# A change to a kernel

A Trainium2 kernel in raw Bass. Each change is traced through the code before it is run; then its result is given, and at the end why.

## The inputs

The reference program's inputs, by name, type and shape:

~~~text
L0_attn_x: float32 [16, 512, 128]
L0_attn_qkv_w: float32 [384, 128]
L0_attn_qkv_b: float32 [384]
L0_attn_proj_w: float32 [128, 128]
L0_attn_proj_b: float32 [128]
L0_ffn_router_w: float32 [160, 128]
L0_ffn_expert_bias: float32 [160]
L0_ffn_w_gate: float32 [160, 64, 128]
L0_ffn_w_down: float32 [160, 128, 64]
L0_ffn_w_gate_shared: float32 [64, 128]
L0_ffn_w_down_shared: float32 [128, 64]
L0_c: float32 [16, 128]
L0_wmod: float32 [128, 768]
~~~

## The kernel

This version passes the check below. Parts that the changes do not touch are left out, as marked.

~~~python
from contextlib import ExitStack
import concourse.bass as bass
import concourse.mybir as mybir
from concourse.alu_op_type import AluOpType as ALU
F32, BF16, I32, U32 = mybir.dt.float32, mybir.dt.bfloat16, mybir.dt.int32, mybir.dt.uint32
ACT = mybir.ActivationFunctionType
AX = mybir.AxisListType
P = 128
NB, S, D = 16, 512, 128
NT = S // P
# ... lines 11 to 17 stand in the diff
NGRP1, NGRP = NPAGE1 // GRP, NPAGE // GRP
PCOL1 = -(-LATE * SPAN // P)
PCOL = PCOL1 - (-(NB - LATE) * SPAN // P)
SLOTS = 8
MAXROW = 48
Q_RUNS = ((0, (0, 0, 0)), (3, (1, 1)), (5, (2,)))
K_RUNS = ((0, (0, 1, 2)), (3, (0, 1)), (5, (0,)))
EPS = 1e-5
SCALE = 1.0 / HD ** 0.5
NEG = -3.0e38
WROW = INTER + D
PACK = GRP * INTER + GRP * D // 2
TAKEN = float(2 ** 18)
# ... lines 31 to 38 stand in the diff
    def done(self, ins, name):
        assert self.names[self.k % len(self.names)] == name, (name, self.names[self.k % len(self.names)])
        self.k += 1
        ins.then_inc(self.sem, 1)
    def wait(self, eng, name, n):
        wait(eng, self.sem, n * len(self.names) + self.names.index(name) + 1)
def wait(eng, sem, value):
    if value > 0:
        eng.wait_ge(sem, value)
def merge(*streams):
    timed = []
    for order, (steps, start, end, *lag) in enumerate(streams):
        share = (end - start) / len(steps)
        for k, step in enumerate(steps):
            for j, (name, f) in enumerate(step.items()):
                at = start + share * (k + 0.5 + j * (lag[0] if lag else 0.9) / max(len(step) - 1, 1))
                timed.append((at, order, k, j, {name: f}))
    return [t[-1] for t in sorted(timed, key=lambda t: t[:4])]
def run(eng_name, eng, steps):
    for step in steps:
        if eng_name in step:
            step[eng_name](eng)
def build(nc, x, wts, brow, wexp, wpack, wds, const, constb, restb, out):
    with ExitStack() as ctx:
# ... lines 63 to 66 left out
        qd = nc.dram_tensor("q_stacks", (NB, 2, 64, 8 * S), BF16, kind="Internal").ap()
        kd = nc.dram_tensor("k_stacks", (NB, 2, 64, 8 * S), BF16, kind="Internal").ap()
        pages = nc.dram_tensor("pages", (NPAGE * P, D), F32, kind="Internal").ap()
        results = nc.dram_tensor("results", (NPAGE * P, D), F32, kind="Internal").ap()
# ... lines 71 to 76 left out
        at = 0
        for name, width in (("wq", D), ("wqr", D), ("wk", D), ("wkr", D), ("wv", D), ("wp", D), ("rw", NE),
                            ("wmod", 6 * D), ("cT", NB), ("wgs", INTER), ("bq", 1), ("bqr", 1), ("bk", 1),
# ... lines 80 to 88 left out
        ident = c_all[:, 2 * S:2 * S + P]
# ... lines 90 to 94 left out
        shelf = sb("shelf", [P, 10, S], BF16)
        part = {"q": shelf[:, 0:3, :], "k": shelf[:, 3:6, :]}
        masked, rest_rows = shelf[:, 6:8, :], shelf[:, 8:10, :]
        work = sb("work", [P, 6, S])
# ... lines 99 to 111 left out
        qm = sb("qm", [P, 2, 2, S], BF16)
        km = sb("km", [P, 2, 2, S], BF16)
# ... lines 114 to 167 left out
        MX, ST, PV, MA, MB = bank[0:2], bank[2:5], bank[5], bank[6], bank[7]
        s_w, s_const, s_x, s_zero, s_set, s_zfill, s_rest = (
            sem(n) for n in ("s_w", "s_const", "s_x", "s_zero", "s_set", "s_zfill", "s_rest"))
# ... lines 171 to 173 left out
        pre_g = Events(sem("pre_g"), ["rstd", "q_rest", "q_3", "k_rest", "k_3"])
        pre_a = Events(sem("pre_a"), ["hT", "q_1", "q_2", "k_1", "v", "k_2"])
        pre_p = Events(sem("pre_p"), ["T", "q_a", "q_b", "k_a", "k_b", "v"])
        s_store = {"q": sem("s_store_q"), "k": sem("s_store_k")}
        s_mxp, s_mxd = sem("s_mxp"), sem("s_mxd")
# ... lines 179 to 191 left out
        post_g = Events(sem("post_g"), ["rstd", "hit", "four", "two", "wts"])
        s_scat = sem("s_scat")
# ... lines 194 to 200 left out
        def plain_rows(e, n):
            for w, d in enumerate((qd, kd)):
                e.dma_start(d[bass.ds(n, 1), :, MAXROW:64].rearrange("o a r (g t) -> (r g) (o a) t", t=S),
                            rest_rows[:, w:w + 1, :].broadcast_to([P, 2, S])).then_inc(s_rest, 16)
# ... lines 205 to 285 left out
        ZG = 4
# ... lines 287 to 294 left out
        def clear(e, z):
            dst = pages[bass.ds(z * (ZG * GRP * P), ZG * GRP * P), :].rearrange("(b p r) c -> p b (r c)", b=ZG, p=P)
            src = free_rows[:, :, :].rearrange("p (o r) c -> p o (r c)", o=1).broadcast_to([P, ZG, GRP * D])
            e.dma_start(dst, src).then_inc(s_zfill, 16)
# ... lines 299 to 306 left out
        def pre(n):
            steps = []
            def ln(e):
                if n in X_DONE:
                    e.wait_ge(s_x, X_DONE[n])
                pre_p.wait(e, "T", n - 1)
# ... lines 313 to 327 left out
            def norm(e, half):
                if half == 0:
                    pre_g.wait(e, "rstd", n)
                    pre_p.wait(e, "T", n - 1)
# ... lines 332 to 336 left out
            def tr(e):
                pre_d.wait(e, "xn", n)
                wait(e, s_fina, n - 1)
                if n == 0:
                    e.wait_ge(s_const, 80)
                else:
                    pre_a.wait(e, "v", n - 1)
                for t in range(NT):
                    last = e.transpose(MA[:, t * P:(t + 1) * P], xn[:, t, :], ident)
                pre_p.done(last, "T")
            def modulate(e):
                pre_p.wait(e, "T", n)
# ... lines 349 to 354 left out
            for w, prev in (("q", None), ("k", "q")):
                def proj_a(e, w=w, prev=prev):
                    if prev is None:
                        pre_a.wait(e, "hT", n)
# ... lines 359 to 361 left out
                def rope_a(e, w=w):
                    pre_p.wait(e, w + "_a", n)
# ... lines 364 to 370 left out
                def rope_b(e, w=w):
                    pre_p.wait(e, w + "_b", n)
                    pre_d.done(e.scalar_tensor_tensor(out=rot_b[:, :], in0=MA[:, :], scalar=col["b" + w + "r"],
                                                      in1=sinT, op0=ALU.add, op1=ALU.mult), w + "_b")
                def turned(e, w=w):
                    pre_d.wait(e, w + "_b", n)
                    pre_g.wait(e, "k_rest" if w == "q" else "q_rest", n - 1 if w == "q" else n)
                    pre_d.done(e.tensor_tensor(full[:, :], rot_a[:, :], rot_b[:, :], ALU.add), w)
                def part1(e, w=w):
                    pre_d.wait(e, w, n)
                    wait(e, s_store[w], 16 * 6 * n)
                    pre_a.done(e.activation(part[w][:, 0, :], full[:, :], ACT.Identity), w + "_1")
                def rest1(e, w=w):
                    pre_a.wait(e, w + "_1", n)
                    pre_g.wait(e, "k_3" if w == "q" else "q_3", n - 1 if w == "q" else n)
                    pre_g.done(e.tensor_tensor(rest[:, :], full[:, :], part[w][:, 0, :], ALU.subtract),
                               w + "_rest")
                def part2(e, w=w):
                    pre_g.wait(e, w + "_rest", n)
                    pre_a.done(e.activation(part[w][:, 1, :], rest[:, :], ACT.Identity), w + "_2")
                def part3(e, w=w):
                    pre_a.wait(e, w + "_2", n)
                    pre_g.done(e.tensor_tensor(part[w][:, 2, :], rest[:, :], part[w][:, 1, :], ALU.subtract),
                               w + "_3")
                def store(e, w=w):
                    pre_g.wait(e, w + "_3", n)
                    stacks = (qd if w == "q" else kd)[bass.ds(n, 1)].rearrange("o a r (g t) -> (o a) r g t", t=S)
                    for first, parts in (Q_RUNS if w == "q" else K_RUNS):
                        m = len(parts)
                        for par in range(2):
                            dst = stacks[par, first * 8:(first + m) * 8].rearrange("(s r) g t -> (r g) s t", s=m)
                            src = part[w][par * 64:(par + 1) * 64, parts[0]:parts[0] + (1 if w == "q" else m), :]
                            e.dma_start(dst, src.broadcast_to([64, m, S]) if w == "q" and m > 1 else src) \
                             .then_inc(s_store[w], 16)
# ... lines 405 to 415 left out
            def v_keep(e):
                pre_p.wait(e, "v", n)
# ... lines 418 to 422 left out
        UNITS = 10
# ... lines 424 to 429 left out
        def max_loads(n, quads):
            def load(e, c):
                if c == 0:
                    wait(e, s_rest, 32 * (n + 1))
                for w in "qk":
                    wait(e, s_store[w], 16 * 6 * (n + 1))
                wait(e, s_mxp, n * 4 * UNITS + (c - 1) * UNITS)
                e.dma_start(qm[:, c % 2, :, :].rearrange("p h t -> p (h t)"), stack(qd, n, c)).then_inc(s_ldm[c], 16)
                e.dma_start(km[:, c % 2, :, :].rearrange("p h t -> p (h t)"), stack(kd, n, c)).then_inc(s_ldm[c], 16)
            return [{"sp": lambda e, c=c: load(e, c)} for c in quads]
        def max_unit(n, g):
            c, u = divmod(g, UNITS)
            par = 1 - u % 2
            rows_ = slice(64 * par, 64 * par + 64)
            pieces = unit_half(u, MAX_PIECES)
            def begin(e):
                if u == 0:
                    e.wait_ge(s_ldm[c], 32 * (n + 1))
                wait(e, s_mxd, n * 4 * UNITS + g - 1)
# ... lines 449 to 454 left out
            def reduce(e):
                e.wait_ge(s_mxp, n * 4 * UNITS + g + 1)
# ... lines 457 to 463 left out
                last.then_inc(s_mxd, 1)
            return begin, product, len(pieces), reduce
        def max_end(n):
            def split(e):
                flat = rmax[:, :, :, :].rearrange("p a h i -> p (a h i)")
                e.wait_ge(s_mxd, (n + 1) * 4 * UNITS)
# ... lines 470 to 480 left out
            def turn(e):
                fin_d.wait(e, "m3", n)
                pre_a.wait(e, "v", min(n + 1, NB - 1))
# ... lines 484 to 486 left out
            def keep(e):
                e.wait_ge(s_finp, n + 1)
                wait(e, s_mstore, 32 * n)
                e.activation(rmax_T[:, :], ma_b[0:64, 0:3 * P], ACT.Identity).then_inc(s_fina, 1)
            def store(e):
                wait(e, s_fina, n + 1)
                for par in range(2):
                    dst = qd[bass.ds(n, 1), par].rearrange("o r t -> (o r) t")[MAXROW:MAXROW + 3, :]
                    e.dma_start(dst.rearrange("r (g t) -> g r t", t=P),
                                rmax_T[32 * par:32 * par + 32, :].rearrange("g (r t) -> g r t", t=P)) \
                     .then_inc(s_mstore, 16)
# ... lines 498 to 504 left out
        def exp_loads(n, quads):
            def load(e, c):
                wait(e, s_mstore, 32 * (n + 1))
                wait(e, s_exp, n * 4 * UNITS + (c - 1) * UNITS)
# ... lines 509 to 511 left out
        def exp_unit(n, g):
            c, u = divmod(g, UNITS)
            par = u % 2
# ... lines 515 to 517 left out
            def begin(e):
                if u == 0:
                    e.wait_ge(s_lde[c], 32 * (n + 1))
                wait(e, s_exa, n * 4 * UNITS + g - prev + 1)
# ... lines 522 to 541 left out
            def expo(e):
                e.wait_ge(s_exp, n * 4 * UNITS + g + 1)
# ... lines 544 to 558 left out
        def attend(q):
            n, c = divmod(q, 4)
            def vx(e):
# ... lines 562 to 564 left out
                pre_a.wait(e, "v", n)
                e.activation(v_ext[:, :, 4 * c:4 * c + 4, 0:HD],
                             vh[:, bass.ds(n, 1), :].rearrange("p o (t h d) -> p (o t) h d", t=NT, d=HD)
                             [:, :, 4 * c:4 * c + 4, :], ACT.Identity).then_inc(s_vx, 1)
            def product(e, j):
                e.wait_ge(s_exa, n * 4 * UNITS + c * UNITS + (6, 8, 10, 8)[j])
# ... lines 571 to 580 left out
            def take(e):
                e.wait_ge(s_pv, 4 * n + c + 1)
                wait(e, s_ot, 4 * n + c - 1)
                e.activation(oT[:, c % 2, :], PV[:, :], ACT.Identity).then_inc(s_ov, 1)
# ... lines 585 to 636 left out
        def scatter(e, n, t, k):
# ... lines 638 to 644 left out
            ).then_inc(s_scat, 16)
# ... lines 646 to 652 left out
        def post(n):
# ... lines 654 to 669 left out
            def gate(e):
                P_.wait(e, "proj", n)
                A_.done(e.activation(att, MB[:, :], ACT.Identity, bias=ga_bp[:, bass.ds(n, 1)],
                                     scale=mcol(2, n)), "att")
# ... lines 674 to 841 left out
            for half in range(2):
                def rank(e, half=half):
# ... lines 844 to 847 left out
                    for k in range(2):
                        dst = MB[:, k * NE:(k + 1) * NE]
# ... lines 850 to 884 left out
            def back_keep(e):
                P_.wait(e, "h2", n)
                wait(e, s_scat, 16 * NT * TOPK * n)
                A_.done(e.activation(h2[:, :, :], MB[:, :].rearrange("p (t d) -> p t d", d=D), ACT.Identity), "h2")
            steps.append({"pe": back, "act": back_keep})
            def keep(e):
                D_.wait(e, "pos1", n)
                wait(e, s_scat, 16 * NT * TOPK * n)
# ... lines 893 to 895 left out
                D_.done(e.scalar_tensor_tensor(out=sg[:, :, :], in0=sg[:, :, :], scalar=2.5,
                    in1=sg_sum[:, :].rearrange("p (t o) -> p t o", o=1).broadcast_to([P, NT, TOPK]),
# ... lines 898 to 902 left out
            def same(e):
# ... lines 904 to 909 left out
                G_.done(e.tensor_tensor(flat[:, :, 0:2], flat[:, :, 0:2], flat[:, :, 2:4], ALU.add), "two")
                G_.wait(e, "two", n)
# ... lines 912 to 915 left out
        def scatters(n):
            return [{"pool": lambda e, t=t, k=k: scatter(e, n, t, k)} for t in range(NT) for k in range(TOPK)]
        def paced(steps, i, start, end):
            def step(e, f, at):
                pairs, part = divmod(int(4 * UNITS * at) - 2, 2)
                if pairs >= 0 and (part == 1 or i + 1 >= NB):
                    wait(e, s_exp, 4 * UNITS * i - UNITS + 2 * (pairs + 1))
                elif pairs >= 0:
                    e.wait_ge(s_mxp, 4 * UNITS * (i + 1) + 2 * (pairs + 1))
                f(e)
            share = (end - start) / len(steps)
            return [{"pool": lambda e, f=st["pool"], at=start + share * (k + 0.5): step(e, f, at)}
                    for k, st in enumerate(steps)], start, end
# ... lines 929 to 932 left out
        gb_half = [t[:, :, :, :].rearrange("p a h t -> p (a h t)").bitcast(F32).rearrange("p (n d) -> p n d", d=D)
                   for t in (qm, km)]
        def gb(n):
            return gb_half[n // 8][:, n % 8, :]
        def gate_step(q):
# ... lines 938 to 943 stand in the diff
                for a in range(4):
                    last = e.tensor_scalar(diag4[:, a, :], ident, mod[:, 5, 4 * q + a:4 * q + a + 1], None, ALU.mult)
                last.then_inc(s_gbd, 1)
            def mm(e):
                if q == 0:
                    e.wait_ge(s_fina, NB)
                else:
                    e.wait_ge(s_gba, q)
                e.wait_ge(s_gbd, q + 2)
                e.matmul(MA[:, :], ones_sq, hT[:, :], start=True, stop=True).then_inc(s_gbp, 1)
# ... lines 954 to 959 stand in the diff
                             ACT.Identity).then_inc(s_gba, 1)
            return {"dve": dg, "pe": mm, "act": take}
        hs = [rot_a, rot_b]
        wds_g = [full[:, 0:D], full[:, D:2 * D]]
        SH_UP, SH_DOWN = bank[5], [bank[6], bank[5]]
        def shared():
            up_steps, down_steps = [], []
            for m in range(NB // 2):
# ... lines 968 to 979 left out
                def act(e, m=m, b=b):
                    e.wait_ge(s_shu, m + 1)
                    wait(e, s_shd, m - 1)
                    e.activation(hs[b][:, :], SH_UP[:, :], ACT.Silu).then_inc(s_sha, 1)
# ... lines 984 to 992 left out
                def down(e, m=m, b=b):
                    e.wait_ge(s_sha, m + 1)
                    e.wait_ge(s_shw, m + 1)
                    for t in range(NT):
                        for half in range(2):
                            rows_ = slice(64 * half, 64 * half + 64)
                            last = e.matmul(SH_DOWN[half][:, t * D:(t + 1) * D], hs[b][rows_, t * P:(t + 1) * P],
                                            wds_g[b][rows_, :], start=True, stop=True)
                    last.then_inc(s_shd, 1)
                def add(e, m=m, b=b):
                    e.wait_ge(s_shd, m + 1)
                    for half in range(2):
                        e.tensor_tensor(seq(2 * m + half), seq(2 * m + half),
                                        SH_DOWN[half][:, :].rearrange("p (t d) -> p t d", d=D), ALU.add) \
                         .then_inc(s_shx, 1)
                up_steps.append({"pe": up, "act": act, "dve": scale})
                down_steps.append({"pe": down, "dve": add})
            return [st for m in range(NB // 2) for st in (up_steps[m], down_steps[m])]
        HALF, SHARE, AHEAD1 = 17, 18, 8
        def turn_a(i):
            streams = []
            if i >= -1:
                streams.append((core(i), 0.0, 0.98, 0.95))
            if 0 <= i < NB:
                _, end_turn, end_keep, end_store = max_end(i)
                streams.append(([{"pe": end_turn, "act": end_keep, "sp": end_store}], 0.015, 0.015))
                streams.append((exp_loads(i, (0,)), 0.03, 0.03))
                streams.append((exp_loads(i, (1,)), 0.28, 0.28))
                streams.append((exp_loads(i, (2,)), 0.53, 0.53))
                streams.append((exp_loads(i, (3,)), 0.78, 0.78))
            if -1 <= i <= 1:
                streams.append((first_clears()[(ZSET, 6, 9)[i + 1]:(6, 9, Z0)[i + 1]], (0.5, 0.45, 0.1)[i + 1], (0.6, 0.9, 0.35)[i + 1]))
            if -1 <= i <= 2 and i != 1:
                streams.append((x_loads(*((2, 4), (4, 9), None, (9, NB))[i + 1]), 0.4, 0.5))
            if 1 <= i <= LATE:
                streams.append((clears(i), 0.4, 0.75))
            if -2 < i < NB - 2:
                streams.append(([{"sp": lambda e: plain_rows(e, i + 2)}], 0.05, 0.05))
            if i == -2:
                streams.append((pre(0)[3:], 0.0, 0.52, 0.6))
                streams.append((max_loads(0, (0, 1)), 0.54, 0.56))
                streams.append((pre(1)[:AHEAD1], 0.57, 1.0, 0.6))
            elif i == -1:
                streams.append((pre(1)[AHEAD1:], 0.0, 0.28, 0.6))
                streams.append((max_loads(1, (0,)), 0.86, 0.86))
                streams.append((max_loads(1, (1,)), 0.98, 0.98))
            elif i < NB - 2:
# ... lines 1040 to 1047 stand in the diff
                streams.append((post(i - 1)[:HALF], 0.53, 0.98, 0.6))
            if i >= 3:
                streams.append(paced(scatters(i - 3)[SHARE:], i, 0.0, 0.4))
            if i >= 2:
                streams.append(paced(scatters(i - 2)[:SHARE], i, 0.52, 0.98))
            return merge(*streams)
# ... lines 1054 to 1056 left out
        ends_bc = shelf[:, :, :].rearrange("p a t -> p (a t)").bitcast(F32)
        arena = prob[:, :, :].rearrange("p a b -> p (a b)")
        HALFD = DEEP // 2
        BASE = [UNITS * S * h for h in range(2)]
        w_flat = [arena[:, BASE[g // HALFD] + g % HALFD * GRP * WROW:][:, 0:GRP * WROW] for g in range(DEEP)]
        w_in = [w.rearrange("p (j w) -> p j w", j=GRP) for w in w_flat]
        x_flat = [arena[:, BASE[g // HALFD] + HALFD * GRP * WROW + g % HALFD * GRP * D:][:, 0:GRP * D] for g in range(DEEP)]
        x_in = [x_.rearrange("p (q c) -> p q c", q=GRP) for x_ in x_flat]
        x_T = [qe[:, i, :, :].rearrange("p h t -> p (h t)").bitcast(F32) for i in range(2)]
        h_g = [ke[:, 0, i, :].bitcast(F32) for i in range(2)]
        y_sb = v_ext[:, :, :, :].rearrange("p t h d -> p (t h d)").rearrange("p (g j d) -> p g j d", g=4, j=GRP)
        y8 = vh[:, :, :].rearrange("p n t -> p (n t)").rearrange("p (i k d) -> p i k d", i=TILES, k=TOPK)
        o_sb = oT[:, :, :].rearrange("p a t -> p (a t)").rearrange("p (i d) -> p i d", d=D)
        s_wl = [sem(f"s_wl{g}") for g in range(DEEP)]
        s_xl = [sem(f"s_xl{g}") for g in range(DEEP)]
        s_ys = [sem(f"s_ys{g}") for g in range(4)]
        s_T, s_XT, s_G, s_H, s_Y, s_YD, s_YA = (sem(n) for n in ("s_T", "s_XT", "s_G", "s_H", "s_Y", "s_YD", "s_YA"))
        LAST = NB - 1
        SETS = ((0, LATE, 0, PCOL1), (LATE, NB, PCOL1, PCOL))
        TABDONE = [2 * (last - first) + 2 for _, _, first, last in SETS]
        def table(k):
            n0, n1, c0, c1 = SETS[k]
            ends, done = ends_bc[:, n0 * NE:n1 * NE], s_tabd[k]
            if k == 0:
                ends_junk, last_junk = work[:, 3:6, :], work[:, 2, :]
            else:
                ends_junk, last_junk = work[:, 0:1, :], work[:, 1, :]
            ends_junk = ends_junk.rearrange("p a t -> p (a t)").bitcast(BF16)[:, 0:(n1 - n0) * NE]
            last_junk = last_junk.bitcast(BF16).rearrange("p (c n) -> p c n", n=2 * NB)[:, :, 0:n1 - n0]
            def load(e):
                if k == 0:
                    e.wait_ge(s_mxd, NB * 4 * UNITS)
# ... lines 1089 to 1094 stand in the diff
                e.dma_start(ends, ends_d[0, n0 * NE:n1 * NE].partition_broadcast(P)).then_inc(s_tab[k], 16)
            def count(e, c):
                if c == c0:
                    e.wait_ge(s_tab[k], 16)
# ... lines 1099 to 1104 stand in the diff
                e.tensor_scalar(ends_junk, ends, page_no[:, c:c + 1], 0.0, ALU.is_le, ALU.add,
                                accum_out=small[:, 0, c:c + 1]).then_inc(done, 1)
                e.tensor_scalar(last_junk[:, c - c0, :], ends.rearrange("p (n k) -> p n k", k=NE)[:, :, NE - 1],
                                page_no[:, c:c + 1], 0.0, ALU.is_le, ALU.add,
                                accum_out=small[:, 1, c:c + 1]).then_inc(done, 1)
            def expert(e):
                e.wait_ge(done, 2 * (c1 - c0))
                e.scalar_tensor_tensor(out=small[:, 2, c0:c1], in0=small[:, 1, c0:c1], scalar=-float(NE),
                                       in1=small[:, 0, c0:c1], op0=ALU.mult, op1=ALU.add).then_inc(done, 1)
                e.wait_ge(done, 2 * (c1 - c0) + 1)
                e.tensor_scalar(table_i[:, c0:c1], small[:, 2, c0:c1], float(P), float((NE - 1) * P), ALU.mult, ALU.min) \
                 .then_inc(done, 1)
            def store(e):
                e.wait_ge(done, TABDONE[k])
                e.dma_start(table_d[c0 * P:c1 * P].rearrange("(c p) -> p c", p=P), table_i[:, c0:c1],
                            allow_slow_non_contiguous=True).then_inc(s_tab[k], 16)
            return [{"sp": load}] + [{"dve": lambda e, c=c: count(e, c)} for c in range(c0, c1)] \
                + [{"dve": expert, "sp": store}]
        def table_in(e, k):
            n0, n1, c0, _ = SETS[k]
            e.wait_ge(s_tab[k], 32)
# ... lines 1126 to 1132 stand in the diff
            return bank[6:8] if G > EARLY and G % 2 else bank[3:5]
        def same_banks(G):
            return G - 1 if G <= EARLY else G - 2
        def b_rows(d, G):
            return d[bass.ds(G * GRP * P, GRP * P), :].rearrange("(p q) d -> p (q d)", q=GRP)
        def entry(G):
# ... lines 1139 to 1151 stand in the diff
            at = entry(4 * k)
            if at is not None:
                _, wrow = nc.values_load_multi_w_load_instructions(
                    tab[0:1, bass.ds(at, 4 * GRP)], engines=[mybir.EngineType.SP],
                    min_val=0, max_val=(NE - 1) * P,
                    skip_runtime_bounds_check_because="every entry is a count, at least 0, and cut at the last expert")
# ... lines 1158 to 1164 stand in the diff
                    e.dma_start(w_flat[G % DEEP][:, 0:PACK], wpack[first:first + P, :]).then_inc(s_wl[G % DEEP], 16)
                else:
# ... lines 1167 to 1173 stand in the diff
            if G == NGRP1:
                e.wait_ge(s_scat, 16 * NT * TOPK * NB)
            e.dma_start(x_flat[G % DEEP], b_rows(pages, G)) \
             .then_inc(s_xl[G % DEEP], 16)
        def y_store(e, G):
# ... lines 1179 to 1190 stand in the diff
                                       x_in[G % DEEP][:, q, :], ident)
                last.then_inc(s_T, 1)
            def xt(e):
                e.wait_ge(s_T, G + 1)
                wait(e, s_G, G - 1)
                if G < SWITCH:
                    e.tensor_copy(x_T[G % 2], TX[G % 2][:, :]).then_inc(s_XT, 1)
                else:
                    e.wait_ge(s_XT, G)
                    e.activation(x_T[G % 2], TX[G % 2][:, :], ACT.Identity).then_inc(s_XT, 1)
            def gate(e, G=G - 1):
                e.wait_ge(s_XT, G + 1)
                e.wait_ge(s_wl[G % DEEP], weights_in(G))
                if G == EARLY + 1:
                    e.wait_ge(s_shx, NB)
                else:
                    wait(e, s_H, same_banks(G) + 1)
                for j in range(GRP):
                    half = 64 * (j % 2)
                    last = e.matmul(gt(G)[half:half + 64, (j // 2) * P:(j // 2 + 1) * P],
                                    w_gate(G, j), x_T[G % 2][:, j * P:(j + 1) * P],
                                    start=True, stop=True)
                last.then_inc(s_G, 1)
            def silu(e, G=G - 1):
                e.wait_ge(s_G, G + 1)
                wait(e, s_Y, G - 1)
                e.activation(h_g[G % 2], gt(G)[:, 0:2 * P], ACT.Silu).then_inc(s_H, 1)
            def down(e, G=G - 2):
                e.wait_ge(s_H, G + 1)
                if G == EARLY + 1:
                    e.wait_ge(s_shx, NB)
                    post_a.wait(e, "h2", LAST)
                else:
                    wait(e, s_YD, same_banks(G) + 1)
                    wait(e, s_YA, same_banks(G) + 1)
                for j in range(GRP):
                    half = 64 * (j % 2)
                    last = e.matmul(yp(G)[j % 2][:, (j // 2) * D:(j // 2 + 1) * D],
                                    h_g[G % 2][half:half + 64, (j // 2) * P:(j // 2 + 1) * P],
                                    w_down(G, j), start=True, stop=True)
                last.then_inc(s_Y, 1)
            def y_out(e, par, s_mine, G=G - 2):
                e.wait_ge(s_Y, G + 1)
                wait(e, s_ys[G % 4], 16 * (G // 4))
                dst = y_sb[:, G % 4, par::2, :]
                src = yp(G)[par][:, 0:2 * D].rearrange("p (j d) -> p j d", d=D)
                if par == 0 and G < SWITCH:
                    e.tensor_copy(dst, src).then_inc(s_mine, 1)
# ... lines 1239 to 1255 stand in the diff
        s_gt = [sem(f"s_gt{i}") for i in range(TILES)]
        s_o = [sem(f"s_o{i}") for i in range(TILES)]
        sum_d = Events(sem("sum_d"), ["mul", "sum", "gate", "fin"])
        def gathers(e, n):
            ready = (NE // GRP if n < LATE else 2 * NE // GRP) // 4 + SPAN // GRP // 4 * (n + 1)
            if n == 0:
                e.wait_ge(s_pos, 5)
            for g in range(4):
                e.wait_ge(s_ys[g], 16 * ready)
            for t in range(NT):
# ... lines 1266 to 1269 left out
                for k in range(TOPK):
                    if k % 2 == 0:
                        e.wait_ge(s_Y, min(NGRP, NE // GRP + (T * TOPK + k) // 3))
                    e.indirect_dma_start(
                        out=y8[:, i, k, :], out_offset=None, in_=results[0:ready * 4 * GRP * P, :],
                        in_offset=bass.IndirectOffsetOnAxis(ap=pos_all[:, n, t * TOPK + k:t * TOPK + k + 1], axis=0),
                    ).then_inc(s_gt[i], 16)
        def combine(e, T):
            n, t, i = T // NT, T % NT, T % TILES
            weights = wts_all[:, bass.ds(n, 1), t * TOPK:(t + 1) * TOPK].rearrange("p o (k c) -> p (o k) c", c=1)
            e.wait_ge(s_gt[i], 16 * TOPK * (T // TILES + 1))
            sum_d.done(e.tensor_tensor(y8[:, i, :, :], y8[:, i, :, :], weights.broadcast_to([P, TOPK, D]), ALU.mult), "mul")
# ... lines 1282 to 1285 left out
            sum_d.done(e.tensor_tensor(o_sb[:, i, :], o_sb[:, i, :], gb(n), ALU.mult), "gate")
            sum_d.wait(e, "gate", T)
# ... lines 1288 to 1293 left out
        def spread_rows(e):
            t = [buf.rearrange("p (n k) -> p n k", k=NT * TOPK).bitcast(I32)
                 for buf in (work[:, 0, :], work[:, 1, :], work[:, 2, :])]
# ... lines 1297 to 1301 left out
            e.wait_ge(s_pos, 3)
            e.tensor_tensor(t[0], t[0], t[1], ALU.add).then_inc(s_pos, 1)
            e.wait_ge(s_pos, 4)
            e.tensor_tensor(p_, t[0], t[2], ALU.add).then_inc(s_pos, 1)
        def experts(e, name):
# ... lines 1307 to 1325 stand in the diff
                    b_load(e, k)
                    while PUTS + 13 * stored // 4 < 4 * (k + 1) and stored < NB * NT:
                        put(e, stored)
                        stored += 1
                for T in range(stored, NB * NT):
# ... lines 1331 to 1336 left out
            if name in ("pe", "dve", "act"):
                for G in range(FIRST, NGRP + 3):
                    run(name, e, [b_step(G)])
                    if G in shared_at:
                        run(name, e, shared_at[G])
                    if G == SPREAD and name == "dve":
                        post_g.wait(e, "wts", LAST)
                        spread_rows(e)
                    if G == SWITCH + 2:
                        run(name, e, table(1) if name == "dve" else [])
# ... lines 1347 to 1349 left out
        def beside(steps, first):
            def step(e, f, groups):
                wait(e, s_T, groups)
                f(e)
            return [{"pool": lambda e, f=st["pool"], g=first + 13 * k // len(steps): step(e, f, g)}
# ... lines 1355 to 1366 stand in the diff
                run(name, e, setup[:2] + pre(0)[:1] + setup[2:4] + [pre(0)[1], norm] + setup[4:6] + [turned] + setup[6:])
                for i in range(-2, NB):
                    run(name, e, turn_a(i))
                run(name, e, tail())
                experts(e, name)
            return f
        block = ctx.enter_context(nc.Block())
        block.sync(program("sp"))
# ... lines 1375 to 1378 left out
def kernel(L0_attn_x, L0_attn_qkv_w, L0_attn_qkv_b, L0_attn_proj_w, L0_attn_proj_b, L0_ffn_router_w,
# ... lines 1380 to 1387 left out
    h2, par, d = np.arange(8), np.arange(2), np.arange(HD)
    order = ((2 * h2[None, None, :] + par[:, None, None]) * HD + d[None, :, None]).reshape(-1)
    turned = ((2 * h2[None, None, :] + par[:, None, None]) * HD + ((d + HD // 2) % HD)[None, :, None]).reshape(-1)
    wq, wk, wv = qkv_w[0:D], qkv_w[D:2 * D], qkv_w[2 * D:3 * D]
    bq, bk, bv = qkv_b[0:D], qkv_b[D:2 * D], qkv_b[2 * D:3 * D]
# ... lines 1393 to 1397 left out
    wexp = np.concatenate([wg, np.concatenate([wd, wd], axis=1)], axis=2).reshape(NE * P, WROW)
    gates = wg.reshape(NE // GRP, GRP, P, INTER).transpose(0, 2, 1, 3).reshape(NE * P // GRP, GRP * INTER)
    downs = wd.reshape(NE // GRP, GRP // 2, P, D).transpose(0, 2, 1, 3).reshape(NE * P // GRP, GRP * D // 2)
    wpack = np.concatenate([gates, downs], axis=1)
# ... lines 1402 to 1413 left out
    at = np.arange(S)
# ... lines 1415 to 1430 left out
~~~

## The check

Each version is built for the chip and then run in the instruction-level simulator with its race detector on. The run must end, and the outputs must be finite and agree with the reference within bounds. A version can fail by a data race, a semaphore race, a deadlock, NaN or inf, wrong values, a read of memory that it has not written, or a refusal by the build. The simulator fills memory that was never written with NaN and refuses most reads of bytes that still belong to an earlier tile. The race detector takes semaphore waits and drains, with what follows from them, as order. Queue order serves between TensorE's matmuls and transposes, except in the row-tile case below; on another engine it does not order a compute instruction's write after an earlier compute instruction's read, whatever the distance. It also counts as data races, when nothing orders them, two engines on one PSUM bank and 32-partition quadrant, reads included; two matmuls from different row tiles of one tiling mode into one bank and quadrant; and two Pool instructions in which different Q7 cores both read or both write the same 16 partitions, the cores being counted from each operand's start partition. A wait on an engine's compute instruction covers its earlier compute instructions. Most reads of SBUF or PSUM bytes last written under another tensor's name are refused, padding included.

## Change 1, to the kernel above

~~~diff
--- before.py
+++ after.py
@@ -11,7 +11,7 @@
 H, HD = 16, 8
 NE, TOPK, INTER = 160, 8, 64
 GRP = 4
-LATE = 14
+LATE = 12
 SPAN = S * TOPK // P
 NPAGE1 = NE + LATE * SPAN
 NPAGE = 2 * NE + NB * SPAN
@@ -31,8 +31,9 @@
 TILES = 8
 DEEP = 8
 AHEAD = 4
-SWITCH = 56
-PUTS = 64
+SOON = 16
+SWITCH = 70
+PUTS = 80
 class Events:
     def __init__(self, sem, names):
         self.sem, self.names, self.k = sem, names, 0
@@ -938,6 +939,7 @@
             def dg(e):
                 if q == 0:
                     pre_p.wait(e, "v", NB - 1)
+                    e.wait_ge(s_Y, SOON)
                     e.memset(ones_sq, 1.0).then_inc(s_gbd, 1)
                 else:
                     e.wait_ge(s_gbp, q)
@@ -954,6 +956,7 @@
             def take(e):
                 if q == 0:
                     e.wait_ge(s_mxp, NB * 4 * UNITS)
+                    e.wait_ge(s_T, SOON)
                 e.wait_ge(s_gbp, q + 1)
                 half, at = divmod(4 * q, 8)
                 e.activation(gb_half[half][:, at:at + 4, :].rearrange("p a d -> p (a d)"), MA[:, :],
@@ -1040,8 +1043,7 @@
                 streams.append((pre(i + 2), 0.02, 0.84, 0.6))
                 streams.append((max_loads(i + 2, (0, 1)), 0.87, 0.92))
             if i == NB - 1:
-                streams.append(([gate_step(q) for q in range(4)], 0.05, 0.6))
-                streams.append((table(0), 0.55, 0.9))
+                streams.append((soon(), 0.0, 0.98, 0.6))
             if i >= 2:
                 streams.append((post(i - 2)[HALF:], 0.0, 0.46, 0.6))
             if i >= 1:
@@ -1089,6 +1091,7 @@
                     e.wait_ge(s_rest, 32 * NB)
                     for w in "qk":
                         e.wait_ge(s_store[w], 16 * 6 * NB)
+                    e.wait_ge(s_Y, SOON)
                 else:
                     ends_store(e, NB - 1)
                 e.wait_ge(s_ends, 16 * n1)
@@ -1099,6 +1102,8 @@
                     if k == 0:
                         pre_a.wait(e, "k_2", NB - 1)
                         pre_g.wait(e, "k_3", NB - 1)
+                        for g in range(4):
+                            e.wait_ge(s_ys[g], 16 * (SOON // 4))
                     else:
                         e.wait_ge(s_gbp, 4)
                 wait(e, done, 2 * (c - c0))
@@ -1126,7 +1131,7 @@
             e.dma_start(tab[:, n0 * SPAN:n1 * SPAN], table_d[c0 * P:c0 * P + (n1 - n0) * SPAN].rearrange("(o c) -> o c", o=1)) \
              .then_inc(s_tab[k], 16)
         TX = bank[0:2]
-        FIRST, EARLY, SPREAD = 30, 62, 32
+        FIRST, EARLY, SPREAD = 46, 76, 46
         def gt(G):
             return bank[5] if G > EARLY and G % 2 else bank[2]
         def yp(G):
@@ -1139,13 +1144,22 @@
             if G < NE // GRP or NGRP1 <= G < NGRP1 + NE // GRP:
                 return None
             return G * GRP - NE if G < NGRP1 else G * GRP - 2 * NE
+        soon_x = [t[:, :, :, :].rearrange("p a h t -> p (a h t)").bitcast(F32).rearrange("p (g c) -> p g c", g=2)
+                  for t in (qm, km)]
+        soon_w = [shelf[:, 4 * r:4 * r + 4, :].rearrange("p a t -> p (a t)").bitcast(F32).rearrange("p (g c) -> p g c", g=2)
+                  for r in range(2)]
+        soon_T = work[:, 2:4, :].rearrange("p g t -> p (g t)")
+        soon_h = work[:, 0, :]
+        soon_y = work[:, 4:6, :].rearrange("p g (j d) -> p (g j) d", d=D)
+        def w_known(G):
+            return soon_w[G // 2 % 2][:, G % 2, :] if G < SOON else w_flat[G % DEEP]
         def w_gate(G, j):
             return w_in[G % DEEP][:, j, 0:INTER] if entry(G) is not None else \
-                w_flat[G % DEEP][:, j * INTER:(j + 1) * INTER]
+                w_known(G)[:, j * INTER:(j + 1) * INTER]
         def w_down(G, j):
             half = slice(64 * (j % 2), 64 * (j % 2) + 64)
             at = GRP * INTER + (j // 2) * D
-            return w_in[G % DEEP][half, j, INTER:WROW] if entry(G) is not None else w_flat[G % DEEP][half, at:at + D]
+            return w_in[G % DEEP][half, j, INTER:WROW] if entry(G) is not None else w_known(G)[half, at:at + D]
         def weights_in(G):
             return 16 * sum(1 if entry(g) is None else GRP for g in range(G % DEEP, G + 1, DEEP))
         def b_load(e, k):
@@ -1158,7 +1172,7 @@
             for g in range(4):
                 G = 4 * k + g
                 wait(e, s_Y, G - DEEP + 1)
-                if G >= DEEP:
+                if G >= SOON + DEEP:
                     e.wait_ge(s_xl[(G - AHEAD) % DEEP], 16 * ((G - AHEAD) // DEEP + 1))
                 if at is None:
                     first = (G if G < NGRP1 else G - NGRP1) * P
@@ -1167,7 +1181,7 @@
                     for j in range(GRP):
                         e.dma_start(w_in[G % DEEP][:, j, :], wexp[bass.ds(wrow[g * GRP + j], P), :]) \
                          .then_inc(s_wl[G % DEEP], 16)
-                if G >= DEEP:
+                if G >= SOON + DEEP:
                     rows_in(e, G)
         def rows_in(e, G):
             wait(e, s_T, G - DEEP + 1)
@@ -1179,12 +1193,98 @@
             e.wait_ge(s_YD, G + 1)
             e.wait_ge(s_YA, G + 1)
             e.dma_start(b_rows(results, G), y_sb[:, G % 4, :, :].rearrange("p j d -> p (j d)")).then_inc(s_ys[G % 4], 16)
+        def soon_load(e, m):
+            if m == 0:
+                e.wait_ge(s_scat, 16 * NT * TOPK * LATE)
+                e.wait_ge(s_mxd, NB * 4 * UNITS)
+                e.wait_ge(s_rest, 32 * NB)
+                for w in "qk":
+                    e.wait_ge(s_store[w], 16 * 6 * NB)
+            wait(e, s_T, 2 * (m - 1))
+            for G in (2 * m, 2 * m + 1):
+                e.dma_start(soon_x[m % 2][:, G % 2, :], b_rows(pages, G)).then_inc(s_xl[G % DEEP], 16)
+            wait(e, s_Y, 2 * (m - 1))
+            for G in (2 * m, 2 * m + 1):
+                e.dma_start(soon_w[m % 2][:, G % 2, :], wpack[G * P:(G + 1) * P, :]).then_inc(s_wl[G % DEEP], 16)
+        def soon_step(m):
+            groups = (2 * m, 2 * m + 1)
+            def tr(e):
+                if m == 0:
+                    e.wait_ge(s_mxd, NB * 4 * UNITS)
+                wait(e, s_YD, 2 * m)
+                wait(e, s_YA, 2 * m)
+                for G in groups:
+                    e.wait_ge(s_xl[G % DEEP], 16 * (G // DEEP + 1))
+                    for q in range(GRP):
+                        last = e.transpose(TX[G % 2][:, :].rearrange("d (p q) -> d q p", q=GRP)[:, q, :],
+                                           soon_x[m % 2][:, G % 2, q * D:(q + 1) * D], ident)
+                last.then_inc(s_T, 2)
+            def xt_even(e):
+                e.wait_ge(s_T, 2 * m + 2)
+                if m == 0:
+                    pre_a.wait(e, "k_2", NB - 1)
+                    pre_g.wait(e, "k_3", NB - 1)
+                wait(e, s_G, 2 * m)
+                e.tensor_copy(soon_T[:, 0:GRP * P], TX[0][:, :]).then_inc(s_XT, 1)
+            def xt_odd(e):
+                e.wait_ge(s_T, 2 * m + 2)
+                if m == 0:
+                    pre_g.wait(e, "k_3", NB - 1)
+                wait(e, s_G, 2 * m)
+                e.activation(soon_T[:, GRP * P:2 * GRP * P], TX[1][:, :], ACT.Identity).then_inc(s_XT, 1)
+            def gate(e):
+                e.wait_ge(s_XT, 2 * m + 2)
+                for G in groups:
+                    e.wait_ge(s_wl[G % DEEP], weights_in(G))
+                    for j in range(GRP):
+                        half = 64 * (j % 2)
+                        last = e.matmul(TX[G % 2][half:half + 64, (j // 2) * P:(j // 2 + 1) * P], w_gate(G, j),
+                                        soon_T[:, (G % 2 * GRP + j) * P:(G % 2 * GRP + j + 1) * P], start=True, stop=True)
+                last.then_inc(s_G, 2)
+            def silu(e):
+                e.wait_ge(s_G, 2 * m + 2)
+                if m == 0:
+                    pre_p.wait(e, "v", NB - 1)
+                wait(e, s_Y, 2 * m)
+                for two in range(2):
+                    e.activation(soon_h[:, two * 2 * P:(two + 1) * 2 * P], TX[two][:, 0:2 * P], ACT.Silu).then_inc(s_H, 1)
+            def down(e):
+                e.wait_ge(s_H, 2 * m + 2)
+                for j in range(2 * GRP):
+                    half = 64 * (j % 2)
+                    last = e.matmul(TX[j % 2][:, (j // 2) * D:(j // 2 + 1) * D],
+                                    soon_h[half:half + 64, (j // 2) * P:(j // 2 + 1) * P],
+                                    w_down(2 * m + j // GRP, j % GRP), start=True, stop=True)
+                last.then_inc(s_Y, 2)
+            def y_out(e, par, s_mine):
+                e.wait_ge(s_Y, 2 * m + 2)
+                for g in range(2 if m else 0):
+                    e.wait_ge(s_ys[(2 * m - 2 + g) % 4], 16 * ((2 * m - 2 + g) // 4 + 1))
+                dst, src = soon_y[:, par::2, :], TX[par][:, :].rearrange("p (j d) -> p j d", d=D)
+                if par == 0:
+                    e.tensor_copy(dst, src).then_inc(s_mine, 2)
+                else:
+                    e.activation(dst, src, ACT.Identity).then_inc(s_mine, 2)
+            def store(e):
+                e.wait_ge(s_YD, 2 * m + 2)
+                e.wait_ge(s_YA, 2 * m + 2)
+                for G in groups:
+                    e.dma_start(b_rows(results, G), work[:, 4 + G % 2, :]).then_inc(s_ys[G % 4], 16)
+            return [{"pe": tr, "dve": xt_even, "act": xt_odd}, {"pe": gate, "act": silu},
+                    {"pe": down, "dve": lambda e: y_out(e, 0, s_YD), "act": lambda e: y_out(e, 1, s_YA)}, {"act": store}]
+        def soon():
+            loads = [{"sp": lambda e, m=m: soon_load(e, m)} for m in range(SOON // 2)]
+            steps = loads[0:2]
+            for m in range(SOON // 2):
+                steps += soon_step(m) + loads[m + 2:m + 3]
+            return steps
         def b_step(G):
             pe, dve, act = [], [], []
             def tr(e):
                 e.wait_ge(s_xl[G % DEEP], 16 * (G // DEEP + 1))
-                if G == 0:
-                    e.wait_ge(s_mxd, NB * 4 * UNITS)
+                if G < SOON + 2:
+                    e.wait_ge(s_YD, SOON)
+                    e.wait_ge(s_YA, SOON)
                 wait(e, s_XT, G - 1)
                 for q in range(GRP):
                     last = e.transpose(TX[G % 2][:, :].rearrange("d (p q) -> d q p", q=GRP)[:, q, :],
@@ -1239,17 +1339,17 @@
                 else:
                     wait(e, s_mine, G)
                     e.activation(dst, src, ACT.Identity).then_inc(s_mine, 1)
-            if 0 <= G - 2 < NGRP:
+            if SOON <= G - 2 < NGRP:
                 pe.append(down)
                 (dve if G - 2 < SWITCH else act).append(lambda e: y_out(e, 0, s_YD))
                 act.append(lambda e: y_out(e, 1, s_YA))
-            if 0 <= G - 1 < NGRP:
+            if SOON <= G - 1 < NGRP:
                 pe.append(gate)
                 act.append(silu)
             if G < NGRP:
                 pe.append(tr)
                 (dve if G < SWITCH else act).append(xt)
-            if 0 <= G - 3 < NGRP:
+            if SOON <= G - 3 < NGRP:
                 act.append(lambda e: y_store(e, G - 3))
             return {name: (lambda e, fs=fs: [f(e) for f in fs])
                     for name, fs in (("pe", pe), ("dve", dve), ("act", act)) if fs}
@@ -1307,19 +1407,18 @@
             if name == "sp":
                 for h in range(2):
                     e.wait_ge(s_pv, 4 * NB - 1 + h)
-                    if h == 0:
-                        e.wait_ge(s_scat, 16 * NT * TOPK * LATE)
-                    for G in range(HALFD * h, HALFD * (h + 1)):
+                    for G in range(SOON + HALFD * h, SOON + HALFD * (h + 1)):
                         rows_in(e, G)
-                    b_load(e, h)
+                    b_load(e, SOON // 4 + h)
+                run(name, e, table(0)[-1:])
                 table_in(e, 0)
                 stored = 0
-                for k in range(DEEP // 4, NGRP // 4):
-                    if k == 6:
+                for k in range((SOON + DEEP) // 4, NGRP // 4):
+                    if k == 6 + SOON // 4:
                         run(name, e, table(1)[:1])
                     if k == NE // GRP // 4:
                         e.wait_ge(s_tab[0], 48)
-                    if k == 20:
+                    if k == 20 + SOON // 4:
                         run(name, e, table(1)[1:])
                         table_in(e, 1)
                         e.wait_ge(s_tab[1], 48)
@@ -1355,12 +1454,13 @@
                     for k, st in enumerate(steps)]
         shared_at = {}
         for k, st in enumerate(shared()):
-            shared_at.setdefault(SPREAD + 2 + 7 * k // 4, []).append(st)
+            shared_at.setdefault(SPREAD + 1 + 7 * k // 4, []).append(st)
         def tail():
             return merge((core(NB), 0.0, 0.15, 0.95), (post(NB - 2)[HALF:], 0.0, 0.22, 0.6), (scatters(NB - 3)[SHARE:], 0.0, 0.2),
-                         (post(NB - 1), 0.25, 0.7, 0.6), (beside(scatters(NB - 2), 0), 0.24, 0.62),
-                         (beside(scatters(NB - 1), 15), 0.71, 1.0),
-                         ([b_step(G) for G in range(FIRST)], 0.13, 1.0, 0.0))
+                         (post(NB - 1), 0.25, 0.7, 0.6), (beside(scatters(NB - 2), SOON), 0.24, 0.62),
+                         (beside(scatters(NB - 1), SOON + 15), 0.71, 1.0),
+                         ([gate_step(q) for q in range(4)], 0.1, 0.45), (table(0)[:1], 0.0, 0.0), ([{"dve": st["dve"]} for st in table(0)[1:]], 0.1, 0.2),
+                         ([b_step(G) for G in range(SOON, FIRST)], 0.13, 1.0, 0.0))
         def program(name):
             def f(e):
                 norm, turned = ({k: f for k, f in pre(0)[2].items() if (k == "dve") == first} for first in (True, False))
~~~

### Trace

1. The hunks, in order.
 - `LATE` 14 → 12: page sets, `SETS`, `ready`.
 - `SOON = 16`, `SWITCH` 70, `PUTS` 80.
 - `dg` waits `s_Y`; `take` waits `s_T`.
 - Turn 15 runs `soon()` instead of the gate steps and `table(0)`.
 - The `table(0)` load waits `s_Y`; `count` waits `s_ys`.
 - `FIRST`, `EARLY`, `SPREAD` become 46, 76, 46.
 - `soon_*` views on `qm`, `km`, `shelf`, `work`; `w_known`.
 - `b_load` thresholds.
 - `soon_load`, `soon_step`, on banks 0 and 1.
 - `b_step` from group 16.
 - `experts` shifted by 16 groups; `shared_at` at `SPREAD + 1`; `tail` takes the gate steps and the table.

2. Constants. SPAN = 32, NPAGE1 = 160+384 = 544, NPAGE = 832, NGRP1 = 136, NGRP = 208, PCOL1 = 3, PCOL = 3+1 = 4. `SETS` = ((0,12,0,3),(12,16,3,4)). Set 0 junk is 12·160 = 1920 bf16 in 3072; set 1 is 640 in 1024. `ready` at n=11 is 10+24 = 34, or 136 groups = NGRP1; at n=15 it is 20+32 = 52, or 208. These agree. The distribution of `clears` and the scatter's target range are left out.

3. View sizes. `qm` is 2·2·512 bf16 = 4096 B = 1024 F32, so two groups of 512 = GRP·D. Four `shelf` rows are 4096 B, two groups of PACK = 256+256 = 512. `soon_T` is 1024 F32 and `soon_y` is 8·128. All fit, and all are views of the same tensors, so no foreign name is read.

4. Does `soon_load(0)` see finished scatters? It waits `s_scat` ≥ 16·32·12 = 6144. By turn 14, `scatters(12)[:18]` is also on Pool, so could its increments meet the wait? `back_keep` for block 12 holds `h2` until `wait(e, s_scat, 16 * NT * TOPK * n)` = 6144, so the boundary is reached only by blocks 0 to 11. The last scatters of block 11 are in turn 14, before this load, so no cycle forms.

5. SP order in turn 15. `soon()` has 2+32+6 = 40 steps, share 0.0245. Load 0 stands at 0.012, ahead of `end_store` at 0.015. Could it block that store? Its waits are `s_mxd` 640, `s_rest` 512, `s_store` 1536 and the scatter count. Max block 15 ends before `split(15)`, which `end_turn` at 0.015 needs. `plain_rows` last ran in turn 13, and so did `pre(15)`. Nothing waits on a later SP instruction.

6. Load reuse. `soon_load(2)` writes `soon_x[0]` after `s_T` ≥ 2 and `soon_w[0]` after `s_Y` ≥ 2, that is, after step 0's transposes and down matmuls. Load 7 waits 12 on both, covering step 5. It stands after step 5 in the list, so its waits are reachable. `s_xl[0]` receives groups 0, 8, 16: group 8 is issued after `s_T` ≥ 6, past group 0's consumption. Group 16's `rows_in` waits `s_T` ≥ 9, which load 8's transpose precedes. The counts cannot mix.

7. One soon step, m=0, then m=3, then m=7. `tr` adds 2 to `s_T`. `xt_even` and `xt_odd` each add 1 to `s_XT`; `gate` waits 2, 8, 16. Can one engine run ahead and supply both? The next `xt_even` needs `s_T` 2m+4, whose `tr` waits `s_YD` and `s_YA` at 2m+2, after this gate. So no. `silu` adds two to `s_H`; `down` waits 2m+2.

8. Banks. `xt_even` reads bank 0 on VectorE and `xt_odd` bank 1 on ScalarE. `gate` overwrites both only after both copies. `silu` reads both while VectorE is held by `s_Y`. `down` follows `s_H`. `y_out` again splits 0 and 1. In `down`, rows 0–63 go to `TX[0]` and rows 64–127 to `TX[1]`; the Trainium skill's PSUM page makes different row tiles in one bank a collision, and here each row tile has its own bank. Every matmul has `start=True` and none accumulates, so cleared bits harm nothing.

9. Indices. For j=5, m=0: `soon_h[64:128, 256:384]`, group 1, j%4 = 1. `gate` put group 1, j=1 in `TX[1]` rows 64–127, columns 0:128, and `silu` moved it to columns 256:384. `w_down(1, 1)` takes rows 64–127 at column 256. Output goes to `TX[1]` column block 2, then `soon_y` page 1+2·2 = 5, which is `work[:, 5]` page 1. The store writes it for G=1. Correct, with the main path's row layout.

10. `work` reuse. Slices 2 to 5 are first written after `k_3` of block 15; `part3` itself waited on `k_2`, so ScalarE needs only `k_3`. PE reads are covered by `s_T`, since a wait covers earlier PE instructions. Slice 0 is written by `silu` after `pre_p` "v" as well. Which pre-stage names lie in `work` is left out. `soon_y` at m≥1 waits both stores of m−1: at m=1, `s_ys[0]` and `s_ys[1]` ≥ 16; at m=7, `s_ys[0]` and `s_ys[1]` ≥ 64, the stores of groups 12 and 13.

11. Does `count` write slices that a store still reads? It waits `s_ys[g]` ≥ 64 for all four. Store 16 cannot supply that count, because `y_out` of group 16 waits `s_ys[0]` ≥ 64 first. The table load over `shelf` waits `s_Y` ≥ 16. `dg` waits `s_Y` ≥ 16 before touching the old `soon_h` space, and `take` waits `s_T` ≥ 16 before overwriting `qm`. The load's `s_ends` wait, 16·12, meets `ends_store` lines left out.

12. Handover at group 16. `tr(16)` waits `s_YD`, `s_YA` ≥ 16, so banks 0 and 1 are free. `xt(16)` needs `s_T` 17. `gate(16)` needs `s_H` ≥ 16, and `weights_in(16)` = 48 with three packed loads on `s_wl[0]`. `down(16)` needs `s_YD`, `s_YA` ≥ 16. `b_step(16)` drops gate and down for 15 and 14 through the `SOON <=` guards. The b-steps keep their old tail positions, so gate 16 follows the last attention product as group 0's did.

13. SP in `experts`: `rows_in` 16–19 and `b_load(4)`, then 20–23 and `b_load(5)`, then the table store, then k from 6. `run(name, e, table(0)[-1:])` issues the store that `tail` left out on SP, since `tail` kept only its `dve` half; VectorE computes the table in `tail` after the SP load there. Table entries are first needed at k=10, after the 48 wait. `table(1)` is loaded at k=10 and stored at k=24: `b_load(23)` needs `s_Y` ≥ 88, while VectorE makes the table at G=72. No cycle.

14. Shared steps run from 47 to 47+26 = 73; `EARLY + 1` = 77 waits `s_shx` 16, already reachable. `beside` waits run 16–28 and 31–43, within the 46 groups transposed by the end of the tail. `spread_rows` comes at 46, the loop's first group.

15. Is `then_inc(s_T, 2)` accepted? The Trainium skill's overview gives compute semaphores an increment of 1. No printed builder rule refuses 2, and whether omitted lines use it is not shown. This stays a small risk of a refusal.

16. Weighing. No printed line gives an unordered access, a cycle or a wrong index. The riskiest new access is table 0's junk over `soon_y` while result stores drain, closed by the four `s_ys` waits at 64. Next is `soon_w` and `soon_x` reuse, closed by `s_Y` and `s_T` at 2(m−1). What remains is the increment of 2 and the omitted `LATE`-dependent lines. A pass is forecast.

Verdict before the run: it passes the check (chance of passing: 73 in 100).

### Result

The version passed the check. It also gave the right result on a Trainium2 chip.

## Why change 1 passed

A near version deadlocked:

~~~text
DeadlockException: Deadlock detected!
simulate(): machine quiescent with 9 timeline(s) still parked — deadlock:
  Core 0: PE waits for SP, SP waits for DVE, DVE waits for PE.
  Core 0: PE is stuck at I-17970 (EventSemaphore, just before kernel.py:1290): s_xl0 (Sem168) is 32 and must be >= 48. SP I-1104 (DMACopy, kernel.py:1190) would add 16, but comes 2 instructions after I-1101, where SP is stuck; 23 more instructions would add to it.
  Core 0: SP is stuck at I-1101 (DMACopy, kernel.py:1124): s_tabd1 (Sem148) is 0 and must be >= 8. DVE I-26457 (TensorScalarPtr, kernel.py:1110) would add 1, but comes 74 instructions after I-26347, where DVE is stuck; 7 more instructions would add to it.
[cut]
~~~

From that version to this one:

~~~diff
--- before.py
+++ after.py
@@ -34,5 +34,5 @@
 SOON = 16
 SWITCH = 70
-PUTS = 64
+PUTS = 80
 class Events:
     def __init__(self, sem, names):
@@ -1411,12 +1411,13 @@
                         rows_in(e, G)
                     b_load(e, SOON // 4 + h)
+                run(name, e, table(0)[-1:])
                 table_in(e, 0)
                 stored = 0
                 for k in range((SOON + DEEP) // 4, NGRP // 4):
-                    if k == 6:
+                    if k == 6 + SOON // 4:
                         run(name, e, table(1)[:1])
                     if k == NE // GRP // 4:
                         e.wait_ge(s_tab[0], 48)
-                    if k == 20:
+                    if k == 20 + SOON // 4:
                         run(name, e, table(1)[1:])
                         table_in(e, 1)
@@ -1459,5 +1460,5 @@
                          (post(NB - 1), 0.25, 0.7, 0.6), (beside(scatters(NB - 2), SOON), 0.24, 0.62),
                          (beside(scatters(NB - 1), SOON + 15), 0.71, 1.0),
-                         ([gate_step(q) for q in range(4)], 0.1, 0.45), (table(0), 0.3, 0.6),
+                         ([gate_step(q) for q in range(4)], 0.1, 0.45), (table(0)[:1], 0.0, 0.0), ([{"dve": st["dve"]} for st in table(0)[1:]], 0.1, 0.2),
                          ([b_step(G) for G in range(SOON, FIRST)], 0.13, 1.0, 0.0))
         def program(name):
~~~

The tightest place is the handover from the tail to `experts` on SP. `tail` keeps only SP's `table(0)[:1]`, at 0.0. The table store is issued by `run(name, e, table(0)[-1:])`, after `rows_in` and `b_load` for groups 16 to 23.

VectorE's four table steps stand at 0.1125, 0.1375, 0.1625 and 0.1875. The transposed copies of groups 16 and 17 stand at 0.1445 and 0.1735, ahead of the last one. Both groups are loaded before the store, so VectorE reaches the end of the table and SP is released.

The near version merged all of `table(0)` into the tail at 0.3 to 0.6, SP store included. SP parked at the store with `s_tabd1` 0 of 8. Eight is TABDONE[0] = 2·3+2, and one adder plus "7 more" is eight, so this is table 0. Its rows for group 16 came after it, so PE parked on `s_xl0` 32 of 48. VectorE's counts stood behind group 16's copy, which needs that transpose: likely where it parked, as the message does not name its wait.

The rule comes from the code and the message: each engine executes its own list in order, so a wait must not stand before the issue it indirectly needs. The near version's `PUTS`, `k == 6` and `k == 20` differences have no run of their own.

The trace in hindsight. The forecast was right. Step 13 decided it: it placed the table store behind `rows_in` 16–23. It closed with "No cycle" without placing VectorE's table steps among the tail's b-steps, which is where the near version failed.

Step 6 is false in "which load 8's transpose precedes": the soon loads are 0 to 7, and `s_T` ≥ 9 is met by step 4's transposes, which bring it to 10.

Step 11's "the old soon_h space" for `dg` rests on left-out placements, as do parts of steps 2, 4 and 10. Step 15's doubt about `then_inc(s_T, 2)` is settled: the build and the chip run accepted it. No step examined `PUTS`.

To carry over. When work is moved to another point of a per-engine list, place its waiting instruction on one engine and its producers on the others among the neighbouring loads and copies, and check that no producer sits behind a load issued after the wait.
